# A change to a kernel

A Trainium2 kernel in raw Bass. Each change is traced through the code before it is run; then its result is given, and at the end why.

## The inputs

From the reference program:

~~~python
kernel_name = 'mk_flamingo_gated_d2_seqx_r8_2fed6c'
~~~

The reference program's inputs, by name, type and shape:

~~~text
x: float32 [8, 128, 256]
ctx_2048: float32 [8, 128, 256]
g_xattn: float32 [2]
g_ffn: float32 [2]
L0_xattn_ssm_kernel: float32 [16, 256]
L0_xattn_D: float32 [16]
L0_ffn_w_gate: float32 [256, 8]
L0_ffn_w_gate_up: float32 [8, 256, 256]
L0_ffn_w_down: float32 [8, 128, 256]
L0_ffn_w_sh_gate_up: float32 [256, 1024]
L0_ffn_w_sh_down: float32 [512, 256]
L1_ffn_w_router: float32 [256, 32]
L1_ffn_corr_bias: float32 [32]
L1_ffn_gate_w: float32 [32, 256, 176]
L1_ffn_up_w: float32 [32, 256, 176]
L1_ffn_down_w: float32 [32, 176, 256]
L1_ffn_sh_gate_w: float32 [256, 352]
L1_ffn_sh_up_w: float32 [256, 352]
L1_ffn_sh_down_w: float32 [352, 256]
~~~

## The kernel

This version passes the check below. Parts that the changes do not touch are left out, as marked.

~~~python
from contextlib import ExitStack
import numpy as np
import concourse.bass as bass
from concourse import mybir
from concourse.alu_op_type import AluOpType as ALU
F32 = mybir.dt.float32
F32R = mybir.dt.float32r
BF16 = mybir.dt.bfloat16
U32 = mybir.dt.uint32
ACT = mybir.ActivationFunctionType
AX = mybir.AxisListType
P = 128
B, S, D = 8, 128, 256
T = B * S
KT = D // P
HALF = 512
NHALF = T // HALF
HB = HALF // S
A_HEADS, A_HD = 16, 8
C_HEADS, C_HD = 16, 16
# ... lines 21 to 26 stand in the diff
LOWEST = -3.0e38
EXPERTS = [8, 32]
TOPK = [2, 6]
GROUPS, GSIZE, TOPG = 8, 4, 4
HID = [128, 176]
SHARED = [4, 3]
# ... lines 33 to 35 left out
GU = 2 * KT * P
WCOLS = GU + D
def build(nc, a, out):
    with ExitStack() as ctx:
        def sb(name, shape, dt=F32):
            return ctx.enter_context(nc.sbuf_tensor(name, shape, dt))
        def sem(name):
            return ctx.enter_context(nc.semaphore(name))
        X = sb("X", [P, B, D])
        xh = sb("xh", [P, B, D])
        xT_hi = sb("xT_hi", [P, KT, T], F32R)
        xT_lo = sb("xT_lo", [P, KT, T], F32R)
        ident = sb("ident", [P, P])
        ident_bf = sb("ident_bf", [P, P], BF16)
        gates = sb("gates", [P, 4])
        tgates = sb("tgates", [P, 4])
        bnst = sb("bnst", [P, B, 6])
        mv = sb("mv", [P, B, 2])
        rstd = sb("rstd", [P, B])
        nt1 = sb("nt1", [P, B])
        nt2 = sb("nt2", [P, B])
        magic = sb("magic", [P, B], U32)
# ... lines 58 to 70 stand in the diff
        w_lo = [sb(f"w_lo{k}", [P, WCOLS], F32R) for k in range(2)]
        ARENA = 15 * 1024
        arena = sb("arena", [P, ARENA])
        at = [0]
        def take(*shape):
            n = int(np.prod(shape))
            v = arena[:, at[0]:at[0] + n]
            at[0] += n
            assert at[0] <= ARENA, at[0]
            if len(shape) == 1:
                return v
# ... lines 82 to 89 stand in the diff
        oA = take(KT * B, S)
        at[0] = 0
        sg = take(T)
        hh = take(T)
# ... lines 94 to 101 stand in the diff
        gmask = take(B, GROUPS)
        at[0] = 0
        Sm = [take(HQ, S) for _ in range(2)]
        Pm = [[take(HQ, S) for _ in range(NQ)] for _ in range(2)]
        PTs = [take(HQ, S) for _ in range(2)]
        qc = [take(KT, S) for _ in range(2)]
        xr = [take(D) for _ in range(2)]
        mx = [take(HQ) for _ in range(2)]
        oC = take(C_HEADS, C_HD)
# ... lines 111 to 119 stand in the diff
        norm_ready = sem("norm_ready")
# ... lines 121 to 160 stand in the diff
                for t in range(KT):
                    sp.dma_start(KBD[rows, :, t, h, :], a["ctx_T"][t, rows]).then_inc(in_kbd, 16)
            def expert_loads(n):
                q, R = L[n], ROUTED[n]
                def weights(t, k):
                    sp.wait_ge(q["wlo_d"], t + 1)
                    sp.dma_start(w_raw[:, k, :], a[f"w{n}"][t + 2]).then_inc(w_in[n][k], 16)
# ... lines 168 to 178 left out
                if n == 0:
                    sp.dma_start(comb_dram[0], combT[0:EXPERTS[0], :]).then_inc(q["comb_out"], 16)
                else:
                    rep = HID[1] // CHUNK
# ... lines 183 to 192 stand in the diff
                        t = 2 * i + (SHARED[n] + k)
                        weights(t, (SHARED[n] + k) % 2)
                        sp.wait_ge(q["sc_done"], 4 * i + 2 * (k + 1))
# ... lines 196 to 201 left out
            for q in range(B // 2):
                sp.wait_ge(x_new, 8 + q + 1)
                sp.dma_start(out[2 * q:2 * q + 2].rearrange("b s d -> s b d"), X[:, 2 * q:2 * q + 2, :]).then_inc(out_done, 16)
# ... lines 205 to 227 stand in the diff
                    pool.wait_ge(conv_done, h - 1)
                src = kT3[:, :, bass.ds(h * A_HD, A_HD)]
                pool.tensor_tensor(kv[k], src.unsqueeze(3).broadcast_to([P, KT * B, A_HD, A_HD]),
                                   src.unsqueeze(2).broadcast_to([P, KT * B, A_HD, A_HD]), ALU.mult).then_inc(kv_ready, 1)
            pool.wait_ge(in_kT, 16)
            for k in range(2):
                key_value(k, k, True)
# ... lines 235 to 253 stand in the diff
                    act.wait_ge(w_in[n][k], 16 * (t // 2 + 1) if landed is None else landed)
                    if not (isinstance(t, int) and t < 2):
                        act.wait_ge(q["gu_done"], 2 * t - 2)
                    act.copy(w_hi[k][:, :GU], w_raw[:, k, :GU]).then_inc(q["whi_gu"], 1)
                def step(t, k, landed=None, last=False):
                    if not last:
                        split_gu(t + 1, 1 - k, landed)
                    if not (isinstance(t, int) and t < 2):
                        act.wait_ge(q["down_done"], t - 1)
                    act.copy(w_hi[k][:, GU:], w_raw[:, k, GU:]).then_inc(q["whi_d"], 1)
                    for h in range(NHALF):
                        act.wait_ge(q["gu_done"], 2 * t + (h + 1))
                        act.activation(sg[:, h * HALF:(h + 1) * HALF], bank[2 * h], ACT.Silu).then_inc(q["silu_done"], 1)
                    for h in range(NHALF):
# ... lines 268 to 277 stand in the diff
                    act.activation(rt[1][:, :, 0:E], rt[0][:, :, 0:E], ACT.Exp).then_inc(q["router_act"], 1)
                else:
# ... lines 280 to 300 stand in the diff
                act.wait_ge(q_T, b + 1)
                act.copy(qc[k], bank[6][:, 0:D].rearrange("p (t s) -> p t s", t=KT)).then_inc(q_out, 1)
            def exponentials(b, k, j):
                act.wait_ge(sm_ready, NQ * b + (j + 1))
# ... lines 305 to 326 left out
        def _(dve):
            class Chain:
                def __init__(self):
                    self.n = 0
                def add(self, ins):
                    ins.then_inc(dve_step, 1)
                    self.n += 1
                def wait(self):
                    dve.wait_ge(dve_step, self.n)
                def link(self, ins):
                    self.add(ins)
                    self.wait()
            chain = Chain()
            link = chain.link
# ... lines 341 to 426 stand in the diff
                link(dve.tensor_reduce(rs[0], logits, AX.X, ALU.max))
                dve.tensor_tensor(rt[0][:, :, 0:E], logits, over(rs[0], E), ALU.subtract).then_inc(q["router_in"], 1)
            def route0(q):
                E, K = EXPERTS[0], TOPK[0]
                e, p, sel, c = (rt[k][:, :, 0:E] for k in (1, 2, 3, 4))
# ... lines 432 to 435 left out
                top_mask(p, E, K, sel)
                link(dve.tensor_tensor(c, p, sel, ALU.mult))
# ... lines 438 to 446 stand in the diff
                hi2, lo2 = (rt[k].rearrange("p b e -> p (b e)")[:, 0:B * GROUPS * 2] for k in (4, 5))
                chain.add(dve.tensor_tensor(hi2, pair[:, :, 0], pair[:, :, 1], ALU.max))
                chain.add(dve.tensor_tensor(lo2, pair[:, :, 0], pair[:, :, 1], ALU.min))
                chain.wait()
# ... lines 451 to 460 left out
                fill = rt[4].rearrange("p b e -> p (b e)")[:, 0:B * GROUPS]
                gm = gmask.rearrange("p b g -> p (b g)")
                link(dve.tensor_scalar(fill, gm, 1.0, -LOWEST, ALU.subtract, ALU.mult))
# ... lines 464 to 470 stand in the diff
                def split_gu(t, k):
                    dve.wait_ge(q["whi_gu"], t + 1)
                    dve.tensor_tensor(w_lo[k][:, :GU], w_raw[:, k, :GU], w_hi[k][:, :GU].bitcast(F32),
                                      ALU.subtract).then_inc(q["wlo_gu"], 1)
                def step(t, k, r=None, last=False):
# ... lines 476 to 480 left out
                    for h in range(NHALF):
# ... lines 482 to 486 left out
                            dve.tensor_tensor(hh[:, cols], sg[:, cols], bank[2 * h + 1], ALU.mult).then_inc(q["h_done"], 1)
                        else:
                            index, slot, landed = r
                            if h == 0:
                                dve.wait_ge(c_in[n][slot], landed)
                            dve.tensor_tensor(hh[:, cols], sg[:, cols], cb[slot][:, cols], ALU.mult).then_inc(q["sc_done"], 1)
                            dve.wait_ge(q["sc_done"], 2 * index + (h + 1))
                            dve.tensor_tensor(hh[:, cols], hh[:, cols], bank[2 * h + 1], ALU.mult).then_inc(q["h_done"], 1)
                    for h in range(NHALF):
                        cols = slice(h * HALF, (h + 1) * HALF)
# ... lines 497 to 525 stand in the diff
            def less_maximum(b, j, first=False):
                scores = bank[j].rearrange("p (h s) -> p h s", h=HQ)
                dve.wait_ge(s_ready, NQ * b + (j + 1))
                dve.tensor_reduce(mx[j % 2], scores, AX.X, ALU.max).then_inc(mx_ready, 1)
# ... lines 530 to 533 left out
            def add_heads(b):
                o = bank[7][:, 0:C_HEADS * (C_HD + 1)].rearrange("p (h c) -> p h c", h=C_HEADS)
                dve.wait_ge(pv_ready, b + 1)
                dve.reciprocal(rC[0], o[:, :, C_HD]).then_inc(o_out, 1)
                dve.wait_ge(o_out, 4 * b + 1)
                dve.tensor_scalar(rC[1], rC[0], tgates[:, 1:2], None, ALU.mult).then_inc(o_out, 1)
                dve.wait_ge(o_out, 4 * b + 2)
                dve.tensor_tensor(oC, o[:, :, 0:C_HD], over(rC[1], C_HD), ALU.mult).then_inc(o_out, 1)
# ... lines 542 to 561 stand in the diff
                    attend(2 * i + (1 + k), (1 + k) % 2)
# ... lines 563 to 600 stand in the diff
                    for t in range(KT):
                        c = (b % 2) * D + t * P
                        mm = pe.transpose(bank[q][:, c:c + P], oA[:, t * B + b, :], ident[:])
# ... lines 604 to 614 stand in the diff
                        for g in range(2):
                            m = 0
                            for c in range(KT):
                                w = slice((g * KT + c) * P, (g * KT + c + 1) * P)
                                for wp, xp in ((w_hi[k], xT_hi), (w_hi[k], xT_lo), (w_lo[k], xT_hi)):
                                    mm = pe.matmul(bank[2 * h + g], wp[:, w], xp[:, c, x], start=m == 0, stop=m == 3 * KT - 1)
                                    m += 1
                        mm.then_inc(q["gu_done"], 1)
                def down(t, k, first=False, last=False):
                    pe.wait_ge(q["wlo_d"], t + 1)
                    for h in range(NHALF):
                        pe.wait_ge(q["hlo_done"], 2 * t + (h + 1))
                        x = slice(h * HALF, (h + 1) * HALF)
                        for c in range(KT):
                            w = slice(GU + c * P, GU + (c + 1) * P)
# ... lines 630 to 660 stand in the diff
                    for k in range(2):
                        gate_up(2 * i + (S0 + k), (S0 + k) % 2)
                        down(2 * i + (S0 + k - 1), (S0 + k - 1) % 2)
                for t in range(N - 2, N):
                    gate_up(t, t % 2)
# ... lines 666 to 673 stand in the diff
                            mm = pe.transpose(bank[p][:, c:c + P], yT[:, t, b * S:(b + 1) * S], ident[:])
                    mm.then_inc(q["yT_ready"], 1)
            experts(0, 1, 1)
            def queries(b, k):
# ... lines 678 to 680 left out
                for t in range(KT):
                    mm = pe.transpose(bank[6][:, t * S:(t + 1) * S], xr[k][:, t * P:(t + 1) * P], ident[:])
                mm.then_inc(q_T, 1)
            def scores(b, k, j, first=False):
                if j == 0:
                    pe.wait_ge(q_out, b + 1)
                if not first:
                    pe.wait_ge(sm_ready, NQ * b + (j + 1 - NQ))
                t, h = j // (NQ // KT), HQ * (j % (NQ // KT))
# ... lines 690 to 695 stand in the diff
                        scores(b + 1, 1 - k, j)
                    pe.wait_ge(exp_done, NQ * b + (j + 1))
                    if not (first and j < 2):
                        pe.wait_ge(pt_out, NQ * b + (j - 1))
                    for h in range(HQ):
                        mm = pe.transpose(bank[4 + j % 2][:, h * S:(h + 1) * S], Pm[k][j][:, h, :], ident[:])
# ... lines 702 to 717 stand in the diff
            for j in range(NQ):
                scores(0, 0, j, first=True)
            attend(0, 0, first=True)
            with pe.Fori(0, 2) as i:
                for k in range(2):
                    attend(2 * i + (1 + k), (1 + k) % 2)
# ... lines 724 to 729 stand in the diff
    g, u = (w.reshape(KT, P, n, P).transpose(2, 1, 0, 3).reshape(n, P, KT * P) for w in (gate, up))
    return np.concatenate([g, u, down.reshape(n, P, D)], axis=2)
def _flat(w):
    return w.transpose(1, 0, 2).reshape(D, -1)
def _lay_out(i):
    pad = SHARED[1] * P - i["L1_ffn_sh_gate_w"].shape[1]
# ... lines 736 to 738 left out
    ctx_v = np.ones((S, B, C_HEADS, C_HD + 1), np.float32)
    ctx_v[..., :C_HD] = i["ctx_2048"].transpose(1, 0, 2).reshape(S, B, C_HEADS, C_HD)
    return {
        "x": i["x"],
# ... lines 743 to 749 stand in the diff
        "wr1": i["L1_ffn_w_router"].reshape(KT, P, -1).transpose(1, 0, 2),
        "bias1": i["L1_ffn_corr_bias"],
# ... lines 752 to 771 left out
~~~

## The check

Each version is built for the chip and then run in the instruction-level simulator with its race detector on. The run must end, and the outputs must be finite and agree with the reference within bounds. A version can fail by a data race, a semaphore race, a deadlock, NaN or inf, wrong values, a read of memory that it has not written, or a refusal by the build. The simulator fills memory that was never written with NaN and refuses most reads of bytes that still belong to an earlier tile. The race detector takes semaphore waits and drains, with what follows from them, as order. Queue order serves between TensorE's matmuls and transposes, except in the row-tile case below; on another engine it does not order a compute instruction's write after an earlier compute instruction's read, whatever the distance. It also counts as data races, when nothing orders them, two engines on one PSUM bank and 32-partition quadrant, reads included; two matmuls from different row tiles of one tiling mode into one bank and quadrant; and two Pool instructions in which different Q7 cores both read or both write the same 16 partitions, the cores being counted from each operand's start partition. A wait on an engine's compute instruction covers its earlier compute instructions. Most reads of SBUF or PSUM bytes last written under another tensor's name are refused, padding included.

## Change 1, to the kernel above

~~~diff
--- before.py
+++ after.py
@@ -21,6 +21,7 @@
 TH = P // C_HD
 HQ = 4
 NQ = C_HEADS // HQ
+TOEP = 4
 EPS = 1e-5
 RSQRT_MAGIC = 0x5F3759DF
 MASK = -10000.0 * C_HD ** 0.5
@@ -58,13 +59,11 @@
         V = sb("V", [P, B, C_HEADS, C_HD + 1])
         KBD = sb("KBD", [P, B, KT, TH, S])
         cmask = sb("cmask", [P, HQ, S], BF16)
-        anti = sb("anti", [P, D])
-        skipD = sb("skipD", [P, A_HEADS])
+        lag_rows = sb("lag_rows", [A_HEADS, P + D])
+        skip = sb("skip", [A_HEADS, 1])
         w_raw = sb("w_raw", [P, 2, WCOLS])
         bias1 = sb("bias1", [P, EXPERTS[1]])
         wr = [sb(f"wr{n}", [P, KT, EXPERTS[n]]) for n in range(2)]
-        wr_hi = [sb(f"wr_hi{n}", [P, KT, EXPERTS[n]], F32R) for n in range(2)]
-        wr_lo = [sb(f"wr_lo{n}", [P, KT, EXPERTS[n]], F32R) for n in range(2)]
         h_hi = [sb(f"h_hi{k}", [P, T], F32R) for k in range(2)]
         h_lo = [sb(f"h_lo{k}", [P, T], F32R) for k in range(2)]
         w_hi = [sb(f"w_hi{k}", [P, WCOLS], F32R) for k in range(2)]
@@ -82,8 +81,7 @@
             names = "abcd"[:len(shape)]
             return v.rearrange(f"p ({' '.join(names)}) -> p {' '.join(names)}", **dict(zip(names, shape)))
         kT = take(KT, B, S)
-        toep = take(A_HEADS, D)
-        toepD = [take(D) for _ in range(2)]
+        toep = [take(D) for _ in range(TOEP)]
         kv = [take(KT * B, A_HD, A_HD) for _ in range(2)]
         prod = [take(KT * B, A_HD, A_HD) for _ in range(2)]
         qT = take(KT, T)
@@ -94,8 +92,12 @@
         cb = [take(T) for _ in range(2)]
         combT = take(T)
         yT = take(KT, T)
+        xT = take(KT, T)
         rt = [take(B, EXPERTS[1]) for _ in range(8)]
-        scan = [take(B, 16 + EXPERTS[1]) for _ in range(2)]
+        half_words = take(5, B, 16 + EXPERTS[1]).rearrange("p n b e -> p (n b e)").bitcast(BF16)
+        counts = half_words.rearrange("p (n b e) -> p n b e", n=10, b=B)
+        scan = [counts[:, n, :, :] for n in range(2)]
+        ties, picked = counts[:, 2, :, 0:EXPERTS[1]], counts[:, 3, :, 0:EXPERTS[1]]
         top8 = take(B, 8)
         rs = [take(B) for _ in range(3)]
         comb = take(B, EXPERTS[1])
@@ -111,9 +113,11 @@
         rC = [take(C_HEADS) for _ in range(2)]
         psum = ctx.enter_context(nc.psum_tensor("psum", [P, 8, HALF], F32))
         bank = [psum[:, k, :] for k in range(8)]
-        in_x, in_kT, in_V, in_gates, in_small, in_kbd = (sem(n) for n in
-            ("in_x", "in_kT", "in_V", "in_gates", "in_small", "in_kbd"))
-        in_toep = [sem(f"in_toep{k}") for k in range(2)]
+        in_x = [sem(f"in_x{h}") for h in range(NHALF)]
+        in_kT, in_V, in_gates, in_small, in_kbd = (sem(n) for n in
+            ("in_kT", "in_V", "in_gates", "in_small", "in_kbd"))
+        in_lags, lags_ready, lags_out = sem("in_lags"), sem("lags_ready"), sem("lags_out")
+        in_toep = [sem(f"in_toep{k}") for k in range(TOEP)]
         pool_const, pool_kbd0, pool_v1 = sem("pool_const"), sem("pool_kbd0"), sem("pool_v1")
         dve_step = sem("dve_step")
         act_gates = sem("act_gates")
@@ -121,40 +125,46 @@
         xt_ready = sem("xt_ready")
         xt_out = sem("xt_out")
         xlo_ready = sem("xlo_ready")
-        wr_hi_done, wr_lo_done = sem("wr_hi_done"), sem("wr_lo_done")
-        kv_ready, toepD_ready, conv_done, prod_ready, conv_out = (sem(n) for n in
-            ("kv_ready", "toepD_ready", "conv_done", "prod_ready", "conv_out"))
+        kv_ready, conv_done, prod_ready, conv_out = (sem(n) for n in
+            ("kv_ready", "conv_done", "prod_ready", "conv_out"))
         oT_ready = sem("oT_ready")
         x_new = sem("x_new")
         names = ("logits", "logits_kept", "router_in", "router_act", "comb_ready", "comb_T", "comb_copied",
                  "comb_out", "whi_gu", "whi_d", "wlo_gu", "wlo_d", "gu_done", "down_done", "silu_done",
-                 "sc_done", "h_done", "hhi_done", "hlo_done", "y_copied", "yT_ready")
+                 "sc_done", "h_done", "hhi_done", "hlo_done", "y_bank", "y_copied", "yT_ready", "x_full")
         L = [{name: sem(f"{name}{n}") for name in names} for n in range(2)]
         w_in = [[sem(f"w_in{n}_{k}") for k in range(2)] for n in range(2)]
         c_in = [[sem(f"c_in{n}_{k}") for k in range(2)] for n in range(2)]
         (xr_ready, q_T, q_out, s_ready, mx_ready, sm_ready, exp_done, pt_ready, pt_out, pv_ready, o_out) = (
             sem(n) for n in ("xr_ready", "q_T", "q_out", "s_ready", "mx_ready", "sm_ready", "exp_done",
                              "pt_ready", "pt_out", "pv_ready", "o_out"))
+        c_stats = sem("c_stats")
         out_done = sem("out_done")
         comb_dram = [nc.dram_tensor("comb_rows0", (EXPERTS[0], T), F32, kind="Internal").ap(),
                      nc.dram_tensor("comb_rows1", (ROUTED[1] * P // CHUNK, T), F32, kind="Internal").ap()]
+        lag_dram = nc.dram_tensor("lag_rows_dram", (A_HEADS, P + D), F32, kind="Internal").ap()
         def over(ap, *shape):
             return ap.unsqueeze(len(ap.shape)).broadcast_to([*ap.shape, shape[0]])
-        NORMS_AHEAD = [0, B, 2 * B]
+        XBANK = [[2, 3], [5, 6]]
         routed_pairs = [ROUTED[n] // 2 for n in range(2)]
         block = ctx.enter_context(nc.Block())
         @block.sync
         def _(sp):
+            sp.dma_start(lag_rows[:, P:], a["lags"]).then_inc(in_lags, 16)
+            sp.dma_start(skip[:], a["skip"].unsqueeze(1)).then_inc(in_lags, 16)
             sp.dma_start(kT, a["ctx_T_rev"]).then_inc(in_kT, 16)
-            toep_src = a["lags"]
-            def toeplitz(h0, n):
-                return bass.AP(toep_src.tensor, toep_src.offset + h0 * (P + D) + 1, [[1, P], [P + D, n], [1, D]])
-            sp.dma_start(toep[:, 0:2, :], toeplitz(0, 2)).then_inc(in_toep[0], 16)
-            sp.dma_start(X[:], a["x"].rearrange("b s d -> s b d")).then_inc(in_x, 16)
-            sp.dma_start(toep[:, 2:, :], toeplitz(2, A_HEADS - 2)).then_inc(in_toep[1], 16)
-            for k in range(2):
-                sp.dma_start(w_raw[:, k, :], a["w0"][k]).then_inc(w_in[0][k], 16)
-            sp.dma_start(V[:], a["ctx_v"]).then_inc(in_V, 16)
+            sp.wait_ge(lags_ready, 2)
+            sp.dma_start(lag_dram, lag_rows[:]).then_inc(lags_out, 16)
+            sp.wait_ge(lags_out, 16)
+            toeplitz = bass.AP(lag_dram.tensor, lag_dram.offset + 1, [[1, P], [P + D, A_HEADS], [1, D]])
+            def load_toep(h, k):
+                sp.dma_start(toep[k], toeplitz[:, bass.ds(h, 1), :].rearrange("p o l -> p (o l)")).then_inc(in_toep[k], 16)
+            for k in range(TOEP):
+                load_toep(k, k)
+            with sp.Fori(1, A_HEADS // TOEP) as i:
+                for k in range(TOEP):
+                    sp.wait_ge(conv_done, TOEP * i + (k + 1 - TOEP))
+                    load_toep(TOEP * i + k, k)
             sp.wait_ge(pool_kbd0, 1)
             for h in range(TH):
                 rows = slice(h * C_HD, (h + 1) * C_HD)
@@ -183,10 +193,11 @@
                     sp.dma_start(comb_dram[1].rearrange("(e c) t -> e c t", c=rep),
                                  combT[0:EXPERTS[1], :].unsqueeze(1).broadcast_to([EXPERTS[1], rep, T])
                                  ).then_inc(q["comb_out"], 16)
+                weights(2, 0)
                 sp.wait_ge(q["comb_out"], 16)
                 for k in range(2):
                     combine(k, k)
-                for t in range(2, SHARED[n]):
+                for t in range(3, SHARED[n]):
                     weights(t, t % 2)
                 with sp.Fori(0, routed_pairs[n] - 1) as i:
                     for k in range(2):
@@ -205,23 +216,12 @@
             sp.wait_ge(out_done, 16 * (B // 2))
         @block.gpsimd
         def _(pool):
-            pool.memset(ident[:], 0.0).then_inc(pool_const, 1)
-            pool.memset(ident_bf[:], 0.0).then_inc(pool_const, 1)
-            pool.memset(anti[:], 0.0).then_inc(pool_const, 1)
-            pool.memset(cmask[:], 0.0).then_inc(pool_const, 1)
-            pool.wait_ge(pool_const, 4)
-            pool.affine_select(out=anti[:], in_=anti[:], compare_op=ALU.not_equal, fill=1.0,
-                               base=-(P - 1), pattern=[[1, D]], channel_multiplier=1).then_inc(pool_const, 1)
-            for m in (ident, ident_bf):
+            def diagonal(m, n):
+                pool.memset(m[:], 0.0).then_inc(pool_const, 1)
+                pool.wait_ge(pool_const, n)
                 pool.affine_select(out=m[:], in_=m[:], compare_op=ALU.not_equal, fill=1.0,
                                    base=0, pattern=[[-1, P]], channel_multiplier=1).then_inc(pool_const, 1)
-            pool.affine_select(out=cmask[:], in_=cmask[:], compare_op=ALU.is_ge, fill=MASK,
-                               base=0, pattern=[[0, HQ], [-1, S]], channel_multiplier=1).then_inc(pool_const, 1)
-            pool.dma_start(gates[:], a["gates"].unsqueeze(0).broadcast_to([P, 4])).then_inc(in_gates, 16)
-            pool.dma_start(skipD[:], a["skip"].unsqueeze(0).broadcast_to([P, A_HEADS])).then_inc(in_gates, 16)
-            pool.dma_start(bias1[:], a["bias1"].unsqueeze(0).broadcast_to([P, EXPERTS[1]])).then_inc(in_small, 16)
-            for n in range(2):
-                pool.dma_start(wr[n][:], a[f"wr{n}"]).then_inc(in_small, 16)
+            diagonal(ident, 1)
             kT3 = kT.rearrange("p t b s -> p (t b) s")
             def key_value(h, k, first):
                 if not first:
@@ -235,19 +235,31 @@
             with pool.Fori(1, A_HEADS // 2) as i:
                 for k in range(2):
                     key_value(2 * i + k, k, False)
+            diagonal(ident_bf, 3)
+            pool.memset(cmask[:], 0.0).then_inc(pool_const, 1)
+            pool.wait_ge(pool_const, 5)
+            pool.affine_select(out=cmask[:], in_=cmask[:], compare_op=ALU.is_ge, fill=MASK,
+                               base=0, pattern=[[0, HQ], [-1, S]], channel_multiplier=1).then_inc(pool_const, 1)
             pool.memset(KBD[:], 0.0).then_inc(pool_kbd0, 1)
             pool.wait_ge(in_V, 16)
             pool.memset(V[:, :, :, C_HD:], 1.0).then_inc(pool_v1, 1)
         @block.scalar
         def _(act):
-            act.wait_ge(in_gates, 32)
+            for h in range(NHALF):
+                act.dma_start(X[:, h * HB:(h + 1) * HB, :],
+                              a["x"][h * HB:(h + 1) * HB].rearrange("b s d -> s b d")).then_inc(in_x[h], 16)
+            act.dma_start(gates[:], a["gates"].unsqueeze(0).broadcast_to([P, 4])).then_inc(in_gates, 16)
+            for k in range(2):
+                act.dma_start(w_raw[:, k, :], a["w0"][k]).then_inc(w_in[0][k], 16)
+            for n in range(2):
+                act.dma_start(wr[n][:], a[f"wr{n}"]).then_inc(in_small, 16)
+            act.dma_start(bias1[:], a["bias1"].unsqueeze(0).broadcast_to([P, EXPERTS[1]])).then_inc(in_small, 16)
+            act.dma_start(V[:], a["ctx_v"]).then_inc(in_V, 16)
+            act.wait_ge(in_gates, 16)
             act.activation(tgates[:], gates[:], ACT.Tanh).then_inc(act_gates, 1)
             for n, (h, t) in enumerate((h, t) for h in range(2) for t in range(KT)):
                 act.wait_ge(xt_ready, n + 1)
                 act.copy(qT[:, t, h * HALF:(h + 1) * HALF], bank[2 * t + h]).then_inc(xt_out, 1)
-            act.wait_ge(in_small, 48)
-            for n in range(2):
-                act.copy(wr_hi[n][:], wr[n][:]).then_inc(wr_hi_done, 1)
             def experts(n, transposed):
                 q, S0, N = L[n], SHARED[n], NT[n]
                 def split_gu(t, k, landed=None):
@@ -268,10 +280,15 @@
                         cols = slice(h * HALF, (h + 1) * HALF)
                         act.wait_ge(q["h_done"], 2 * t + (h + 1))
                         act.copy(h_hi[k][:, cols], hh[:, cols]).then_inc(q["hhi_done"], 1)
-                for m, (h, t) in enumerate((h, t) for h in range(2) for t in range(KT)):
-                    act.wait_ge(xt_ready, 4 * transposed + m + 1)
-                    act.copy(xT_hi[:, t, h * HALF:(h + 1) * HALF], bank[2 * t + h]).then_inc(xt_out, 1)
                 split_gu(0, 0)
+                for h in range(NHALF):
+                    cols = slice(h * HALF, (h + 1) * HALF)
+                    for t in range(KT):
+                        act.wait_ge(xt_ready, 4 * transposed + KT * h + t + 1)
+                        act.copy(xT[:, t, cols], bank[XBANK[h][t]]).then_inc(q["x_full"], 1)
+                    for t in range(KT):
+                        act.wait_ge(q["x_full"], KT * h + t + 1)
+                        act.copy(xT_hi[:, t, cols], xT[:, t, cols]).then_inc(xt_out, 1)
                 E = EXPERTS[n]
                 if n == 0:
                     act.wait_ge(q["router_in"], 1)
@@ -280,21 +297,21 @@
                     act.wait_ge(q["logits"], 1)
                     act.activation(rt[1][:, :, 0:E], bank[4][:, 0:B * E].rearrange("p (b e) -> p b e", b=B),
                                    ACT.Sigmoid).then_inc(q["logits_kept"], 1)
-                for t in range(2):
+                for t in range(3):
                     step(t, t % 2)
                 for h in range(NHALF):
                     act.wait_ge(q["comb_T"], h + 1)
                     act.copy(combT[0:E, h * HALF:(h + 1) * HALF], bank[h][0:E, :]).then_inc(q["comb_copied"], 1)
-                for t in range(2, S0):
+                for t in range(3, S0):
                     step(t, t % 2)
                 with act.Fori(0, routed_pairs[n] - 1) as i:
                     for k in range(2):
                         step(2 * i + (S0 + k), (S0 + k) % 2, 16 * i + 16 * ((S0 + k + 1) // 2 + 1))
                 step(N - 2, N % 2)
                 step(N - 1, (N - 1) % 2, last=True)
-                for t in range(KT):
-                    for h in range(NHALF):
-                        act.wait_ge(q["down_done"], N)
+                for h in range(NHALF):
+                    for t in range(KT):
+                        act.wait_ge(q["y_bank"], KT * h + t + 1)
                         act.copy(yT[:, t, h * HALF:(h + 1) * HALF], bank[4 + 2 * t + h]).then_inc(q["y_copied"], 1)
             experts(0, 1)
             def queries(b, k):
@@ -341,86 +358,85 @@
             link(dve.memset(magic[:], RSQRT_MAGIC + 1))
             def statistics():
                 for b in range(B):
-                    chain.add(dve.bn_stats(bnst[:, b, :], X[:, b, :]))
-                chain.wait()
-                for b in range(B):
                     chain.add(dve.bn_aggr(mv[:, b, :], bnst[:, b, :]))
                 chain.wait()
                 link(dve.tensor_scalar(nt2[:], mv[:, :, 1], EPS, None, ALU.add))
                 link(dve.tensor_scalar(nt1[:].bitcast(U32), nt2[:].bitcast(U32), 1, 0xFFFFFFFF,
                                        ALU.logical_shift_right, ALU.bitwise_xor))
                 link(dve.tensor_tensor(rstd[:].bitcast(U32), nt1[:].bitcast(U32), magic[:], ALU.add))
-                for _ in range(4):
+                for _ in range(3):
                     link(dve.scalar_tensor_tensor(out=nt1[:], in0=rstd[:], scalar=-0.5, in1=rstd[:], op0=ALU.mult, op1=ALU.mult))
                     link(dve.tensor_tensor(nt1[:], nt1[:], nt2[:], ALU.mult))
                     link(dve.scalar_tensor_tensor(out=rstd[:], in0=nt1[:], scalar=1.5, in1=rstd[:], op0=ALU.add, op1=ALU.mult))
-            def layer_norm():
-                statistics()
-                for b in range(B):
+            def batch_statistics(b):
+                chain.add(dve.bn_stats(bnst[:, b, :], X[:, b, :]))
+            def norm_rows(b0, b1):
+                for b in range(b0, b1):
                     dve.tensor_scalar(xh[:, b, :], X[:, b, :], mv[:, b, 0:1], rstd[:, b:b + 1],
                                       ALU.subtract, ALU.mult).then_inc(norm_ready, 1)
-            def lag_zero(h, k, first):
+            q3 = qT.rearrange("p t (b s) -> p (t b) s", b=B)
+            def weigh(h, k, first=False):
+                dve.wait_ge(conv_done, h + 1)
                 if not first:
-                    dve.wait_ge(conv_done, h - 1)
-                dve.scalar_tensor_tensor(out=toepD[k], in0=anti[:], scalar=skipD[:, bass.ds(h, 1)], in1=toep[:, bass.ds(h, 1), :].rearrange("p o d -> p (o d)"),
-                                         op0=ALU.mult, op1=ALU.add).then_inc(toepD_ready, 1)
-            q3 = qT.rearrange("p t (b s) -> p (t b) s", b=B)
-            def contract(h, k):
-                dve.wait_ge(conv_done, h + 1)
+                    dve.wait_ge(conv_out, h - 1)
                 y = psum[:, 4 + 2 * k:6 + 2 * k, :].rearrange("p t (b j i) -> p (t b) j i", b=B, j=A_HD)
                 q = q3[:, :, bass.ds(h * A_HD, A_HD)].unsqueeze(2).broadcast_to([P, KT * B, A_HD, A_HD])
                 dve.tensor_tensor(prod[k], y, q, ALU.mult).then_inc(prod_ready, 1)
+            def reduce(h, k):
                 dve.wait_ge(prod_ready, h + 1)
                 dve.tensor_reduce(oA[:, :, bass.ds(h * A_HD, A_HD)], prod[k], AX.X, ALU.add).then_inc(conv_out, 1)
-            dve.wait_ge(in_toep[0], 16)
-            dve.wait_ge(in_gates, 32)
-            dve.wait_ge(pool_const, 8)
+            dve.memset(lag_rows[:, 0:P], 0.0).then_inc(lags_ready, 1)
+            dve.wait_ge(in_lags, 32)
+            dve.tensor_tensor(lag_rows[:, P:P + 1], lag_rows[:, P:P + 1], skip[:], ALU.add).then_inc(lags_ready, 1)
+            for b in range(B):
+                if b % HB == 0:
+                    dve.wait_ge(in_x[b // HB], 16)
+                batch_statistics(b)
+            chain.wait()
+            statistics()
+            norm_rows(0, B)
+            dve.wait_ge(xt_out, 4)
             for k in range(2):
-                lag_zero(k, k, True)
-            dve.wait_ge(in_x, 16)
-            layer_norm()
-            dve.wait_ge(in_toep[1], 16)
-            dve.wait_ge(xt_out, 4)
+                weigh(k, k, first=True)
+            reduce(0, 0)
             with dve.Fori(0, A_HEADS // 2 - 1) as i:
                 for k in range(2):
-                    contract(2 * i + k, k)
-                    lag_zero(2 * i + (k + 2), k, False)
-            for k in range(2):
-                contract(A_HEADS - 2 + k, k)
-            dve.wait_ge(act_gates, 1)
-            def add_banks(ready, gate):
+                    weigh(2 * i + (2 + k), k)
+                    reduce(2 * i + (1 + k), 1 - k)
+            reduce(A_HEADS - 1, 1)
+            def add_banks(ready, gate, before):
                 for q in range(B // 2):
                     dve.wait_ge(ready, q + 1)
-                    dve.scalar_tensor_tensor(out=X[:, 2 * q:2 * q + 2, :].rearrange("p b d -> p (b d)"), in0=bank[q],
-                                             scalar=tgates[:, gate:gate + 1],
-                                             in1=X[:, 2 * q:2 * q + 2, :].rearrange("p b d -> p (b d)"),
+                    rows = X[:, 2 * q:2 * q + 2, :].rearrange("p b d -> p (b d)")
+                    dve.scalar_tensor_tensor(out=rows, in0=bank[q], scalar=tgates[:, gate:gate + 1], in1=rows,
                                              op0=ALU.mult, op1=ALU.add).then_inc(x_new, 1)
-            add_banks(oT_ready, 0)
-            dve.wait_ge(x_new, 4)
-            dve.wait_ge(wr_hi_done, 2)
-            for n in range(2):
-                dve.tensor_tensor(wr_lo[n][:], wr[n][:], wr_hi[n][:].bitcast(F32), ALU.subtract).then_inc(wr_lo_done, 1)
+                    if before < 8:
+                        dve.wait_ge(x_new, before + q + 1)
+                        for b in (2 * q, 2 * q + 1):
+                            batch_statistics(b)
+                chain.wait()
             def top_mask(v, E, K, sel):
                 for b in range(B):
                     chain.add(dve.max(out=top8[:, b, :], in_=v[:, b, :]))
                 chain.wait()
                 kth = top8[:, :, K - 1:K].broadcast_to([P, B, E])
-                eq = rt[7][:, :, 0:E]
-                chain.add(dve.tensor_tensor(sel, v, kth, ALU.is_gt))
-                chain.add(dve.tensor_tensor(eq, v, kth, ALU.is_equal))
+                above, tied = picked[:, :, 0:E], ties[:, :, 0:E]
+                chain.add(dve.tensor_tensor(above, v, kth, ALU.is_gt))
+                chain.add(dve.tensor_tensor(tied, v, kth, ALU.is_equal))
                 chain.wait()
-                chain.add(dve.tensor_reduce(rs[0], sel, AX.X, ALU.add))
-                chain.add(dve.tensor_copy(scan[0][:, :, 16:16 + E], eq))
+                chain.add(dve.tensor_reduce(rs[0], above, AX.X, ALU.add))
+                cur, shift = 0, 1
+                first = scan[0][:, :, 16:16 + E]
+                chain.add(dve.tensor_copy(first, tied))
                 chain.wait()
-                link(dve.tensor_scalar(rs[1], rs[0], -1.0, float(K), ALU.mult, ALU.add))
-                cur, shift = 0, 1
+                chain.add(dve.tensor_scalar(rs[1], rs[0], -1.0, float(K), ALU.mult, ALU.add))
                 while shift < E:
                     link(dve.tensor_tensor(scan[1 - cur][:, :, 16:16 + E], scan[cur][:, :, 16:16 + E],
                                            scan[cur][:, :, 16 - shift:16 - shift + E], ALU.add))
                     cur, shift = 1 - cur, 2 * shift
                 link(dve.tensor_tensor(scan[1 - cur][:, :, 16:16 + E], scan[cur][:, :, 16:16 + E], over(rs[1], E), ALU.is_le))
-                link(dve.tensor_tensor(eq, eq, scan[1 - cur][:, :, 16:16 + E], ALU.mult))
-                link(dve.tensor_tensor(sel, sel, eq, ALU.add))
+                link(dve.tensor_tensor(tied, tied, scan[1 - cur][:, :, 16:16 + E], ALU.mult))
+                link(dve.tensor_tensor(sel, above, tied, ALU.add))
             def softmax_in(q, E):
                 logits = bank[4][:, 0:B * E].rearrange("p (b e) -> p b e", b=B)
                 dve.wait_ge(q["logits"], 1)
@@ -438,9 +454,9 @@
                 link(dve.tensor_reduce(rs[0], c, AX.X, ALU.add))
                 link(dve.reciprocal(rs[1], rs[0]))
                 dve.tensor_tensor(comb[:, :, 0:E], c, over(rs[1], E), ALU.mult).then_inc(q["comb_ready"], 1)
-            def route1(q):
-                E, K = EXPERTS[1], TOPK[1]
-                score, sfc, sel = rt[1], rt[2], rt[3]
+            def groups1(q):
+                E = EXPERTS[1]
+                score, sfc = rt[1], rt[2]
                 dve.wait_ge(q["logits_kept"], 1)
                 link(dve.tensor_tensor(sfc, score, bias1[:].unsqueeze(1).broadcast_to([P, B, E]), ALU.add))
                 pair = sfc.rearrange("p b (x y) -> p (b x) y", y=2)
@@ -464,7 +480,9 @@
                 s4 = sfc.rearrange("p b (g e) -> p (b g) e", e=GSIZE)
                 link(dve.tensor_tensor(s4, s4, over(gm, GSIZE), ALU.mult))
                 link(dve.tensor_tensor(s4, s4, over(fill, GSIZE), ALU.add))
-                top_mask(sfc, E, K, sel)
+            def route1(q):
+                score, sfc, sel = rt[1], rt[2], rt[3]
+                top_mask(sfc, EXPERTS[1], TOPK[1], sel)
                 dve.tensor_tensor(comb, score, sel, ALU.mult).then_inc(q["comb_ready"], 1)
             def experts(n, transposed):
                 q, S0, N = L[n], SHARED[n], NT[n]
@@ -497,29 +515,42 @@
                         dve.wait_ge(q["hhi_done"], 2 * t + (h + 1))
                         dve.tensor_tensor(h_lo[k][:, cols], hh[:, cols], h_hi[k][:, cols].bitcast(F32),
                                           ALU.subtract).then_inc(q["hlo_done"], 1)
-                for m, (h, t) in enumerate((h, t) for h in range(2) for t in range(KT)):
-                    cols = slice(h * HALF, (h + 1) * HALF)
-                    dve.wait_ge(xt_out, 4 * transposed + m + 1)
-                    dve.tensor_tensor(xT_lo[:, t, cols], bank[2 * t + h], xT_hi[:, t, cols].bitcast(F32),
-                                      ALU.subtract).then_inc(xlo_ready, 1)
-                split_gu(0, 0)
-                for s in scan:
-                    chain.add(dve.memset(s[:, :, 0:16], 0.0))
+                def low(h):
+                    for t in range(KT):
+                        cols = slice(h * HALF, (h + 1) * HALF)
+                        dve.wait_ge(xt_out, 4 * transposed + KT * h + t + 1)
+                        dve.tensor_tensor(xT_lo[:, t, cols], xT[:, t, cols], xT_hi[:, t, cols].bitcast(F32),
+                                          ALU.subtract).then_inc(xlo_ready, 1)
+                statistics()
+                norm_rows(0, 6)
+                low(0)
+                norm_rows(6, B)
+                low(1)
                 if n == 0:
                     softmax_in(q, EXPERTS[0])
+                else:
+                    groups1(q)
                 step(0, 0)
+                step(1, 1)
                 (route0 if n == 0 else route1)(q)
-                for t in range(1, S0):
+                for t in range(2, S0):
                     step(t, t % 2)
                 with dve.Fori(0, routed_pairs[n] - 1) as i:
                     for k in range(2):
                         step(2 * i + (S0 + k), (S0 + k) % 2, (2 * i + k, k, 16 * i + 16))
                 for k in range(2):
                     step(N - 2 + k, (N + k) % 2, (ROUTED[n] - 2 + k, k, 16 * routed_pairs[n]), last=k == 1)
-            layer_norm()
+            def split_first(n):
+                dve.wait_ge(L[n]["whi_gu"], 1)
+                dve.tensor_tensor(w_lo[0][:, :GU], w_raw[:, 0, :GU], w_hi[0][:, :GU].bitcast(F32),
+                                  ALU.subtract).then_inc(L[n]["wlo_gu"], 1)
+            split_first(0)
+            for c in counts[:, 0, :, 0:16], counts[:, 1, :, 0:16]:
+                chain.add(dve.memset(c, 0.0))
+            dve.wait_ge(act_gates, 1)
+            add_banks(oT_ready, 0, 0)
             experts(0, 1)
-            add_banks(L[0]["yT_ready"], 2)
-            dve.wait_ge(x_new, 8)
+            add_banks(L[0]["yT_ready"], 2, 4)
             def normed(b, k):
                 dve.tensor_scalar(xr[k], X[:, bass.ds(b, 1), :].rearrange("p o d -> p (o d)"), mv[:, bass.ds(b, 1), 0:1].rearrange("p o c -> p (o c)"), rstd[:, bass.ds(b, 1)],
                                   ALU.subtract, ALU.mult).then_inc(xr_ready, 1)
@@ -542,20 +573,22 @@
                 dve.wait_ge(o_out, 4 * b + 3)
                 xb = X[:, bass.ds(b, 1), :].rearrange("p o d -> p (o d)")
                 dve.tensor_tensor(xb, xb, oC.rearrange("p h c -> p (h c)"), ALU.add).then_inc(o_out, 1)
+                dve.wait_ge(o_out, 4 * b + 4)
+                dve.bn_stats(bnst[:, bass.ds(b, 1), :].rearrange("p o c -> p (o c)"), xb).then_inc(c_stats, 1)
             statistics()
             for b in range(2):
                 normed(b, b)
             for j in range(NQ):
                 less_maximum(0, j, first=True)
             def attend(b, k, first=False, last=False, ahead=True):
-                if not first:
-                    add_heads(b - 1)
                 if ahead:
                     dve.wait_ge(q_out, b + 1)
                     normed(b + 2, k)
-                if not last:
-                    for j in range(NQ):
+                for j in range(NQ):
+                    if not last:
                         less_maximum(b + 1, j)
+                    if j == 0 and not first:
+                        add_heads(b - 1)
             attend(0, 0, first=True)
             with dve.Fori(0, 2) as i:
                 for k in range(2):
@@ -563,38 +596,43 @@
             attend(5, 1)
             attend(6, 0, ahead=False)
             attend(7, 1, last=True, ahead=False)
+            split_first(1)
+            for c in counts[:, 0, :, 0:16], counts[:, 1, :, 0:16]:
+                chain.add(dve.memset(c, 0.0))
             add_heads(7)
-            dve.wait_ge(o_out, 4 * B)
-            layer_norm()
+            dve.wait_ge(c_stats, B)
             experts(1, 2)
-            add_banks(L[1]["yT_ready"], 3)
+            add_banks(L[1]["yT_ready"], 3, 8)
         @block.tensor
         def _(pe):
-            def transpose_norm(n):
+            def transpose_norm(n, banks):
                 for h in range(NHALF):
                     for t in range(KT):
                         for b in range(h * HB, (h + 1) * HB):
                             pe.wait_ge(norm_ready, B * n + b + 1)
                             c = (b - h * HB) * S
-                            mm = pe.transpose(bank[2 * t + h][:, c:c + S], xh[:, b, t * P:(t + 1) * P], ident[:])
+                            mm = pe.transpose(bank[banks[h][t]][:, c:c + S], xh[:, b, t * P:(t + 1) * P], ident[:])
                         mm.then_inc(xt_ready, 1)
-            def convolve(h, k, first):
+            def convolve(h, slot, landed, first=False):
+                k = slot % 2
                 pe.wait_ge(kv_ready, h + 1)
-                pe.wait_ge(toepD_ready, h + 1)
+                pe.wait_ge(in_toep[slot], landed)
                 if not first:
                     pe.wait_ge(prod_ready, h - 1)
-                near, far = toepD[k][:, 0:P], toepD[k][:, P:D]
+                near, far = toep[slot][:, 0:P], toep[slot][:, P:D]
                 kv0, kv1 = (kv[k][:, t * B:(t + 1) * B].rearrange("p b j i -> p (b j i)") for t in range(KT))
                 pe.matmul(bank[4 + 2 * k], near, kv0, start=True, stop=True)
                 pe.matmul(bank[5 + 2 * k], far, kv0, start=True, stop=False)
                 pe.matmul(bank[5 + 2 * k], near, kv1, start=False, stop=True).then_inc(conv_done, 1)
             for k in range(2):
-                convolve(k, k, True)
-            pe.wait_ge(pool_const, 8)
-            transpose_norm(0)
-            with pe.Fori(1, A_HEADS // 2) as i:
-                for k in range(2):
-                    convolve(2 * i + k, k, False)
+                convolve(k, k, 16, first=True)
+            pe.wait_ge(pool_const, 2)
+            transpose_norm(0, [[0, 2], [1, 3]])
+            for k in range(2, TOEP):
+                convolve(k, k, 16)
+            with pe.Fori(1, A_HEADS // TOEP) as i:
+                for k in range(TOEP):
+                    convolve(TOEP * i + k, k, 16 * i + 16)
             pe.wait_ge(conv_out, A_HEADS)
             for q in range(B // 2):
                 for b in (2 * q, 2 * q + 1):
@@ -604,11 +642,13 @@
                 mm.then_inc(oT_ready, 1)
             def experts(n, norm, transposed):
                 q, S0, N, E = L[n], SHARED[n], NT[n], EXPERTS[n]
-                transpose_norm(norm)
-                def gate_up(t, k, first=False, half0_after=None):
+                transpose_norm(norm, XBANK)
+                def gate_up(t, k, first=False):
                     pe.wait_ge(q["wlo_gu"], t + 1)
                     for h in range(NHALF):
-                        if not first:
+                        if first:
+                            pe.wait_ge(xlo_ready, 4 * (transposed - 1) + KT * (h + 1))
+                        else:
                             pe.wait_ge(q["silu_done"], 2 * t + (h - 1))
                             pe.wait_ge(q["h_done"], 2 * t + (h - 1))
                         x = slice(h * HALF, (h + 1) * HALF)
@@ -630,31 +670,33 @@
                             for m, (wp, hp) in enumerate(((w_hi[k], h_hi[k]), (w_hi[k], h_lo[k]), (w_lo[k], h_hi[k]))):
                                 mm = pe.matmul(bank[4 + 2 * c + h], wp[:, w], hp[:, x], start=first and m == 0,
                                                stop=last and m == 2, skip_group_check=True)
-                    mm.then_inc(q["down_done"], 1)
-                pe.wait_ge(xlo_ready, 4 * (transposed - 1) + 4)
-                pe.wait_ge(wr_lo_done, 2)
+                            if last:
+                                mm.then_inc(q["y_bank"], 1)
+                    if not last:
+                        mm.then_inc(q["down_done"], 1)
+                pe.wait_ge(in_small, 48)
                 for b in range(B):
-                    m = 0
+                    pe.wait_ge(q["x_full"], KT * (b // HB + 1))
                     for c in range(KT):
-                        for xp, wp in ((xT_hi, wr_hi[n]), (xT_hi, wr_lo[n]), (xT_lo, wr_hi[n])):
-                            mm = pe.matmul(bank[4][:, b * E:(b + 1) * E], xp[:, c, b * S:(b + 1) * S], wp[:, c, :],
-                                           start=m == 0, stop=m == 3 * KT - 1)
-                            m += 1
+                        mm = pe.matmul(bank[4][:, b * E:(b + 1) * E], xT[:, c, b * S:(b + 1) * S], wr[n][:, c, :],
+                                       start=c == 0, stop=c == KT - 1)
                 mm.then_inc(q["logits"], 1)
                 gate_up(0, 0, first=True)
                 gate_up(1, 1)
                 pe.wait_ge(q["router_in" if n == 0 else "logits_kept"], 1)
                 down(0, 0, first=True)
+                gate_up(2, 0)
+                down(1, 1)
                 pe.wait_ge(q["comb_ready"], 1)
-                pe.wait_ge(q["silu_done"], 3)
-                pe.wait_ge(q["h_done"], 3)
+                pe.wait_ge(q["silu_done"], 5)
+                pe.wait_ge(q["h_done"], 5)
                 for h in range(NHALF):
                     for b in range(h * HB, (h + 1) * HB):
                         c = (b - h * HB) * S
                         mm = pe.transpose(bank[h][0:E, c:c + S], comb[:, b, 0:E], ident[:])
                     mm.then_inc(q["comb_T"], 1)
                 pe.wait_ge(q["comb_copied"], 2)
-                for t in range(2, S0):
+                for t in range(3, S0):
                     gate_up(t, t % 2)
                     down(t - 1, (t - 1) % 2)
                 with pe.Fori(0, routed_pairs[n] - 1) as i:
@@ -666,8 +708,7 @@
                     down(t - 1, (t - 1) % 2)
                 down(N - 1, (N - 1) % 2, last=True)
                 for p in range(B // 2):
-                    if p == 0:
-                        pe.wait_ge(q["y_copied"], KT * NHALF)
+                    pe.wait_ge(q["y_copied"], KT * (2 * p // HB + 1))
                     for b in (2 * p, 2 * p + 1):
                         for t in range(KT):
                             c = (b % 2) * D + t * P
@@ -690,6 +731,17 @@
                 pe.matmul(bank[j], ident_bf[:], cmask[:].rearrange("p h s -> p (h s)"), start=True, stop=False)
                 pe.matmul(bank[j], qc[k][:, t, :], KBD[:, bass.ds(b, 1), t, h:h + HQ, :].rearrange("p o h s -> p (o h s)"),
                           start=False, stop=True).then_inc(s_ready, 1)
+            def values(b, j, wait_out=True):
+                pe.wait_ge(pt_out, NQ * b + (j + 1))
+                if j == 0 and wait_out:
+                    pe.wait_ge(o_out, 4 * b - 1)
+                for h in range(HQ):
+                    head = HQ * j + h
+                    c = head * (C_HD + 1)
+                    mm = pe.matmul(bank[7][:, c:c + C_HD + 1], PTs[j % 2][:, h, :],
+                                   V[:, bass.ds(b, 1), head, :].rearrange("p o c -> p (o c)"), start=True, stop=True)
+                if j == NQ - 1:
+                    mm.then_inc(pv_ready, 1)
             def attend(b, k, first=False, last=False, ahead=True):
                 for j in range(NQ):
                     if not last:
@@ -702,16 +754,12 @@
                     mm.then_inc(pt_ready, 1)
                     if j == 1 and ahead:
                         queries(b + 2, k)
-                    pe.wait_ge(pt_out, NQ * b + (j + 1))
-                    if j == 0 and not first:
-                        pe.wait_ge(o_out, 4 * b - 1)
-                    for h in range(HQ):
-                        head = HQ * j + h
-                        c = head * (C_HD + 1)
-                        mm = pe.matmul(bank[7][:, c:c + C_HD + 1], PTs[j % 2][:, h, :],
-                                       V[:, bass.ds(b, 1), head, :].rearrange("p o c -> p (o c)"), start=True, stop=True)
-                mm.then_inc(pv_ready, 1)
+                    if j > 0:
+                        values(b, j - 1, wait_out=not first)
+                    elif not first:
+                        values(b - 1, NQ - 1)
             pe.wait_ge(pool_v1, 1)
+            pe.wait_ge(pool_const, 6)
             pe.wait_ge(in_kbd, 16 * TH * KT)
             for b in range(2):
                 queries(b, b)
@@ -724,6 +772,7 @@
             attend(5, 1)
             attend(6, 0, ahead=False)
             attend(7, 1, last=True, ahead=False)
+            values(7, NQ - 1)
             experts(1, 2, 2)
 def _pack(gate, up, down):
     n = gate.shape[1] // P
@@ -743,7 +792,7 @@
         "ctx_T": ctx_T,
         "ctx_T_rev": ctx_T[:, ::-1].transpose(1, 0, 2, 3),
         "ctx_v": ctx_v,
-        "lags": np.pad(i["L0_xattn_ssm_kernel"], ((0, 0), (P, 0))),
+        "lags": i["L0_xattn_ssm_kernel"],
         "skip": i["L0_xattn_D"],
         "gates": np.concatenate([i["g_xattn"], i["g_ffn"]]),
         "wr0": i["L0_ffn_w_gate"].reshape(KT, P, -1).transpose(1, 0, 2),
~~~

### Trace

1. Hunks in order.
   - `TOEP = 4`; `lag_rows`/`skip` replace `anti`/`skipD`; the `wr_hi`/`wr_lo` tiles go.
   - Arena: `toep` becomes four slots, `xT` is added, and `scan`, `ties` and `picked` become BF16 views of `counts`.
   - Semaphores: `in_x` pair, `in_lags`, `lags_ready`, `lags_out`, four `in_toep`, `y_bank`, `x_full`, `c_stats`.
   - SP: lags go through `lag_dram`; Toeplitz loads loop; `weights(2, 0)` moves ahead.
   - Pool: constants are split around the key-value loop.
   - ACT: input DMAs; `xT` then `xT_hi`; three steps before the comb copy; `yT` follows `y_bank`.
   - DVE: bn_stats move beside the X updates; `weigh`/`reduce` pipeline; bf16 top mask; `split_first`.
   - PE: slot convolution, XBANK, fp32 logits, `gate_up(2)`/`down(1)` before the comb transposes, `values` one step late.

2. Arena, in fp32 words. Phase one: kT 0-2048, toep to 3072, kv to 5120, prod to 7168, qT to 9216, oA to 11264. Expert phase: sg, hh, cb, combT and yT to 7168, xT to 9216, rt to 11264, half_words (5·8·48 = 1920) to 13184; the small tiles end near 13592 of 15360. Do the early memsets of `counts` strike oA, which PE still reads? They start at 11264, where oA ends. xT lies on qT, last read by `weigh`; ACT writes xT only after `xt_ready`, which follows DVE's norm. The attention phase ends near 7464, so the second memset is clear too. 3840 bf16 = 10·8·48, so the view's shape divides.

3. Lag path. DVE zeroes `lag_rows[:, 0:P]`, waits `in_lags` 32 (two DMAs, the full total), adds `skip` to column P, and `lags_ready` reaches 2. SP waits 2, writes `lag_dram`, and waits 16 before any read. Element (p, l) is index 1+p+l; column 128 comes at p+l = 127, where `anti` held its one. The largest index is 1+127+255 = 383 of 384. Values agree, and completion is semaphore-ordered as the Trainium skill's DMA page requires of a dependent DMA.

4. Toeplitz slots. SP at i=1, k=0 waits `conv_done` 1, at k=3 waits 4; at i=3, k=3 it waits 12, and slot 3 last held head 11. PE waits `16 * i + 16` on that slot's own semaphore. The next DMA on a slot waits for the convolution that waited for the previous one, so no two share a count in flight.

5. Convolution consumers. `weigh(2)` waits `conv_out` 1, given by `reduce(0)`; `weigh(15)` waits 14, given by `reduce(13)`. `reduce(2i+1+k, 1-k)` has matching parity, and head 15 ends it. Convolution h waits `prod_ready` h-1, so its own two of banks 4-7 have been read. Convolutions 0 and 1 need no norm; heads 2 and 3 come after the transposes, so `weigh`'s `xt_out` 4 closes no cycle.

6. Pool constants. Counts run 1,2 (ident), 3,4 (ident_bf), 5,6 (cmask). PE waits 2 before the first transpose and 6 before attention. DVE's removed `pool_const` wait guarded `anti`, which is gone. For `bias1`, DVE has no `in_small` wait: PE waits 48 before logits, and `logits` then `logits_kept` carry the order to `groups1`.

7. Statistics. `bn_stats` after an X update waits `x_new` at `before + q + 1` (1-4, then 5-8); `chain.wait()` ends the pass. Does a DVE write of X pass an earlier DVE read? `norm_rows` raised `norm_ready`, PE waited on it, and `oT_ready`/`yT_ready` return that order. In attention the stats wait `o_out` 4b+4 and `c_stats` 8 precedes `bn_aggr`. Three Newton rounds from a 3% guess already reach fp32 rounding.

8. Norm to xT. DVE does `norm_rows(0, 6)`, `low(0)`, rows 6-7. Could `low(0)` block? It needs `xt_out` 5 and 6; ACT makes both half-0 xT copies and their xT_hi before asking for half 1, and PE's half 0 needs only batches 0-3. No cycle. XBANK puts half 0 in banks 2,3 and half 1 in 5,6. `gate_up(0)` reaches banks 2,3 after `xlo_ready` 4, and `down(0)` reaches 5,6 later still; bank 4's reads are covered by `router_in` or `logits_kept`. Logits wait `x_full` 2 then 4, and each two-matmul group closes before the next `start`, as the Trainium skill's PSUM page asks of groups in one bank.

9. Three steps before routing copies. PE: gate 0, 1, down 0, gate 2, down 1, then `comb_ready`. DVE: steps 0, 1, route, step 2. Gate 2 needs `wlo_gu` 3, made by DVE step 1 from tile 2, which SP loads after `wlo_d` 1. Comb transposes overwrite banks 0 and 1: `silu_done` 5 and `h_done` 5 are exactly tile 2's half 0. ACT step 2 needs tile 3, loaded by `weights(1, 1)`; it needs neither tile 4 nor comb. The `comb_copied` wait and the start of `expert_loads` stand in lines left out. `weights(2, 0)` needs `wlo_d` 3 from DVE step 2, independent of `comb_out`. For n=1, S0=3 makes the `range(3, 3)` loops empty on SP, ACT and PE, while DVE's `range(2, 3)` runs step 2. Tiles agree.

10. Top mask. `rs[1]` is added without a wait, but the next `link` counts it. The zero pads are waited on before the scan. Counts up to 32 are exact in bf16, and the reduction writes fp32 `rs[0]`. `softmax_in` leaves its `rs[0]` read open; steps 0 and 1 wait on ACT work that followed `router_in`, so the rewrite is ordered.

11. Last down. `y_bank` counts h then c: banks 4,6,5,7. ACT waits `KT * h + t + 1` for bank 4+2t+h, the same order. PE's `2 * p // HB` gives 2,2,4,4. The last `down` no longer raises `down_done`; printed waits ask at most N-2.

12. Late `values`. Iteration j transposes j, then multiplies j-1. Is PTs overwritten early? Slot j%2 is rewritten after the transposes of j+2, issued after `values(j)`. Bank 7: `values(b, 0)` waits `o_out` 4b-1, the third step of `add_heads(b-1)`, itself fed by `values(b-1, 3)` in iteration 0. DVE takes `less_maximum(b+1, 0)` first; PE issued that score before this point, and `exp_done` 4b+1 depends on the previous trip. At b=7 `add_heads(6)` runs at j=0, and `values(7, 3)` follows the loop, so `add_heads(7)` gets `pv_ready` 8. ACT's copying lines are left out.

13. `split_first(1)` waits ACT's `split_gu(0, 0)`, now before the xT copies and after ACT's attention. That work needs DVE only up to `add_heads(6)`, already issued, so no ring forms. The old readers of `w_lo[0]` finished in layer 0.

14. Nothing followed led to a fault. The riskiest new access is the comb transposes into banks 0 and 1 with `gate_up(2)` already issued; `pe.wait_ge(q["silu_done"], 5)` and `pe.wait_ge(q["h_done"], 5)` close it. Residual doubt lies in the bf16 bitcast view and in unprinted lines. The forecast is a pass.

Verdict before the run: it passes the check (chance of passing: 82 in 100).

### Result

The version passed the check.

## Why change 1 passed

A near version failed with a data race:

~~~text
PsumBankConflict: PSUM bank conflict (core 0): Activation READ(psum) and the earlier DVE READ(psum) both use PSUM bank 5, partitions 0-31, and nothing orders them: the earlier instruction is DVE instruction #117 and engine Activation is only synchronized with DVE instructions through #116.
Prior Instruction I-1016 : DVE TensorTensor wait:S[xt_out]>=7 out=[dt.float32r@xT_lo_set+512:[[2048, 128], [1, 512]]] in=[dt.float32@psum_set+2560:[[4096, 128], [1, 512]], dt.float32@xT_hi_set+512:[[2048, 128], [1, 512]]] op=AluOpType.subtract  update:S[xlo_ready]++1
[cut]
~~~

From that version to this one:

~~~diff
--- before.py
+++ after.py
@@ -282,10 +282,12 @@
                         act.copy(h_hi[k][:, cols], hh[:, cols]).then_inc(q["hhi_done"], 1)
                 split_gu(0, 0)
-                halves = [(m, h, t) for m, (h, t) in enumerate((h, t) for h in range(NHALF) for t in range(KT))]
-                for m, h, t in halves:
-                    act.wait_ge(xt_ready, 4 * transposed + m + 1)
-                    act.copy(xT_hi[:, t, h * HALF:(h + 1) * HALF], bank[XBANK[h][t]]).then_inc(xt_out, 1)
-                for m, h, t in halves:
-                    act.copy(xT[:, t, h * HALF:(h + 1) * HALF], bank[XBANK[h][t]]).then_inc(q["x_full"], 1)
+                for h in range(NHALF):
+                    cols = slice(h * HALF, (h + 1) * HALF)
+                    for t in range(KT):
+                        act.wait_ge(xt_ready, 4 * transposed + KT * h + t + 1)
+                        act.copy(xT[:, t, cols], bank[XBANK[h][t]]).then_inc(q["x_full"], 1)
+                    for t in range(KT):
+                        act.wait_ge(q["x_full"], KT * h + t + 1)
+                        act.copy(xT_hi[:, t, cols], xT[:, t, cols]).then_inc(xt_out, 1)
                 E = EXPERTS[n]
                 if n == 0:
@@ -518,5 +520,5 @@
                         cols = slice(h * HALF, (h + 1) * HALF)
                         dve.wait_ge(xt_out, 4 * transposed + KT * h + t + 1)
-                        dve.tensor_tensor(xT_lo[:, t, cols], bank[XBANK[h][t]], xT_hi[:, t, cols].bitcast(F32),
+                        dve.tensor_tensor(xT_lo[:, t, cols], xT[:, t, cols], xT_hi[:, t, cols].bitcast(F32),
                                           ALU.subtract).then_inc(xlo_ready, 1)
                 statistics()
~~~

The easiest place to break was the hand-over of the transposed norm from ACT to DVE. The rule: ACT and DVE may not touch one PSUM bank and quadrant unordered, reads included. The message and the Trainium skill's PSUM page agree on it.

The near version has ACT copy each bank to `xT_hi`, raising `xt_out`, and later read the same bank again for `xT` with no wait. `xt_out` lets DVE start its own bank read for `xT_lo`. The message shows exactly that read: `wait:S[xt_out]>=7`, `psum_set+2560`, which is bank 5 (5·512), `XBANK[1][0]`. ACT is ordered only through DVE #116, and the read is #117. The ACT instruction is not named; likely it is the second-pass copy for h=1, t=0.

In the passing version `act.copy(xT[:, t, cols], bank[XBANK[h][t]])` is the only bank read. `xT_hi` comes from `xT` after the `x_full` wait, and DVE subtracts from `xT[:, t, cols]` in SBUF, so DVE touches none of these banks at this stage. PE's later writes follow through `xt_out` and `xlo_ready`.

The kernel before the change let DVE read the bank too, but ACT read each bank once and DVE waited on `xt_out`.

On a chip. No chip run of this version is shown, and a pass in the simulator leaves that open.

The trace in hindsight. The forecast was right. Step 8 came nearest: it followed `xT`, then `xT_hi`, then `low`, and PE's reuse of the banks. It never said that DVE now reads SBUF `xT` or that ACT reads each bank once, and step 14 named the comb transposes as the riskiest access instead.

Step 11 is false in "PE's `2 * p // HB` gives 2,2,4,4": that expression gives 0,0,1,1, and the whole threshold `KT * (2 * p // HB + 1)` gives 2,2,4,4.

Steps 9 and 12 lean on left-out lines, including the DVE `step` body and ACT's copying lines. The pass settles, for the simulator, the doubts over the bf16 bitcast view and the unprinted lines.

To carry over. When a change adds a second consumer of a PSUM bank, list every engine's reads of that bank after each semaphore increment: a read left after the increment that releases another engine's read of the same bank and quadrant is a bank conflict unless another wait orders the two.
